# A change to a kernel

A Trainium2 kernel in raw Bass. Each change is traced through the code before it is run; then its result is given, and at the end why.

## The inputs

From the reference program:

~~~python
kernel_name = 'mk_seq_preln_d1_jaxref_r4_102af7'
~~~

The reference program's inputs, by name, type and shape:

~~~text
L0_attn_x: float32 [8, 512, 256]
L0_attn_qkv_w: float32 [768, 256]
L0_attn_out_w: float32 [256, 256]
L0_ffn_w1_w: float32 [1024, 256]
L0_ffn_w1_s: float32 [1024]
L0_ffn_w2_w: float32 [1024, 256]
L0_ffn_w2_s: float32 [1024]
L0_ffn_h1_w: float32 [1024, 1024]
L0_ffn_h1_s: float32 [1024]
L0_ffn_h2_w: float32 [1024, 1024]
L0_ffn_h2_s: float32 [1024]
L0_ffn_w3_w: float32 [256, 1024]
L0_ffn_w3_s: float32 [256]
~~~

## The kernel

This version passes the check below. Parts that the changes do not touch are left out, as marked.

~~~python
import concourse.bass as bass
from concourse import mybir
from contextlib import ExitStack
F32 = mybir.dt.float32
F32R = mybir.dt.float32r
U16 = mybir.dt.uint16
I32 = mybir.dt.int32
ALU = mybir.AluOpType
ACT = mybir.ActivationFunctionType
AX = mybir.AxisListType
P = 128
NB, SEQ, EMB = 8, 512, 256
HEADS, HD = 16, 16
HID = 1024
NT = SEQ // P
NF = EMB // P
NH = HID // P
HPT = P // HD
NGLOB = 4
SCALE = HD ** -0.5
LN_EPS = 1e-5
FAR_OFF = 3.0e38
UH = 4
UNITS = NT * HEADS // UH
GROUPS = HEADS // UH
LATER = UNITS - GROUPS
FAR = UNITS - 2 * GROUPS
KEYS = 2 * P
COLS = KEYS + NGLOB
SM_RING = 3
STAT_RING = 4
PARTS = 4
PAIRS = HEADS // 2
SPLIT_SCALE = (-SCALE, 1.0)
Q_PARTS, K_PARTS = (0, 0, 1, 1), (2, 3, 2, 3)
SAVES = PARTS
LOADS = 2 * NF
T_LAG, PV_LAG = 2, 3
HALVES = 2 * UNITS
GATED = 2 * NH
DEEP = 2 * NH
HALF = SEQ // 2
STEPS = UNITS + NT
SLOTS, SLOT = NH, HID
H1_AT, H2_AT, DN_AT, UP_AT = 0, NH, 2 * NH, 2 * NH + 2
CHUNKS = UP_AT + 4
DN_SLOTS, UP_SLOTS = (0, 1), (2, 3, 4, 5)
FIRST = {0: H1_AT, 1: H1_AT + 1, 2: UP_AT, 3: UP_AT + 1, 4: UP_AT + 2, 5: UP_AT + 3, 6: H1_AT + 6, 7: H1_AT + 7}
STAGED = [n for n in range(CHUNKS) if n not in FIRST.values()]
CHECKS = CHUNKS // 2
CHECK_AT = 4
DOWN_BANKS = (2, 3, 0, 1)
GELU_TILES = ((0, 4), (4, 6), (6, 7), (7, 8))
BEFORE = ("t0", "t1", "qk0", "qk1", "qk2", "qk3", "gs", "vg")
ROUND = ("t0", "t1", "qk0", "qk1", "qk2", "qk3", "o0", "gs", "o1", "pg0", "o2", "n0", "pg1", "n1", "n2", "o3",
         "vg", "n3")
LN1_STEPS, QK_STEP, GS_STEP = (1, 2), 3, 8
def wait(engine, semaphore, value):
    if value > 0:
        engine.wait_ge(semaphore, value)
def layer_kernel(nc, x, qkvT, outT, ffn_w, ffn_s, s3row, rope, mask, small, out):
    x_v = x.rearrange("b (t p) e -> b p t e", p=P)
    out_v = out.rearrange("b (t p) e -> b t p e", p=P)
    qk_scratch = [[nc.dram_tensor(f"qk_scratch{c % 2}{f}", (2, PAIRS // NF, P, SEQ), F32, kind="Internal").ap()
                   for f in range(NF)] for c in range(2)]
    w_scratch = nc.dram_tensor("w_scratch", (P, CHUNKS * SLOT), F32, kind="Internal").ap()
    W_UP, W_H1 = 0, 2 * NF * HID
    W_H2 = W_H1 + NH * HID
    W_DN = W_H2 + NH * HID
    def chunk_of_weights(n):
        if n < DN_AT:
            layer, m = divmod(n, NH)
            at = (W_H1, W_H2)[layer]
            return ffn_w[:, at:at + NH * HID].rearrange("p (k o) -> p k o", o=HID)[:, :, m * P:(m + 1) * P]
        if n < UP_AT:
            at = W_DN + (n - DN_AT) * SLOT
            return ffn_w[:, at:at + SLOT].rearrange("p (k o) -> p k o", o=P)
        m = 2 * (n - UP_AT)
        return ffn_w[:, W_UP:W_H1].rearrange("p (u o) -> p u o", o=HID)[:, :, m * P:(m + 2) * P]
    ctx = ExitStack()
    with ctx:
        def sem(name):
            return ctx.enter_context(nc.semaphore(name))
        base = (nc.sbuf_base + 31) // 32 * 32
        arena_bytes = (nc.sbuf_usable_end - base) // 32 * 32 - 64
        ctx.enter_context(nc.sbuf_tensor("arena", [P, arena_bytes // 4], F32))
        used = [base]
        def sb(name, shape, dt=F32, at=None):
            size = 4
            for n in shape[1:]:
                size *= n
            if at is None:
                at = used[0]
                used[0] = (at + size + 31) // 32 * 32
                assert used[0] <= base + arena_bytes, (name, used[0] - base, arena_bytes)
            return nc.alloc_sbuf_tensor_at(name, shape, dt, offset=at)
        W = sb("W", [P, SLOTS, SLOT], F32R)
# ... lines 98 to 112 left out
        Ks = sb("Ks", [P, PAIRS, SEQ], F32R)
        Qs = sb("Qs", [P, PAIRS, 2, P], F32R)
        Sm = sb("Sm", [P, SM_RING, UH, COLS])
        PT = sb("PT", [P, 2, 2, UH, P])
# ... lines 117 to 165 left out
        at = 0
# ... lines 167 to 172 left out
        assert at + UH * NGLOB + 4 * UH == small.shape[1]
        def unit_scores(n, lo=0, hi=KEYS):
            return Sm[:, n % SM_RING, :, lo:hi]
        bank = [ctx.enter_context(nc.psum_tensor(f"bank{i}", [P, 512], F32)) for i in range(8)]
        MISC = bank[6]
        consts_loaded = sem("consts_loaded")
        qkv_loaded = sem("qkv_loaded")
        attn_loaded = sem("attn_loaded")
        scratch_written = [sem(f"scratch_written{n}") for n in range(CHUNKS)]
        w_loaded = [sem(f"w_loaded{n}") for n in range(SLOTS)]
        stage_loaded = [sem(f"stage_loaded{n}") for n in range(len(STAGED) // 2)]
        x_loaded = sem("x_loaded")
        x1_loaded = sem("x1_loaded")
        y_copied = sem("y_copied")
        y_stored = sem("y_stored")
        split_saved = [[sem(f"split_saved{f}{kind}") for kind in "qk"] for f in range(NF)]
        stacked = [sem(f"stacked{t}") for t in range(NT)]
        low_added = sem("low_added")
        low_summed = sem("low_summed")
        low_found = sem("low_found")
        low_ready = sem("low_ready")
        bn1_done = sem("bn1_done")
        mv1_done = sem("mv1_done")
        ve1_done = sem("ve1_done")
        rstd1_done = sem("rstd1_done")
        xn1_done = sem("xn1_done")
        ln1_turned = sem("ln1_turned")
        xnT_done = sem("xnT_done")
        qk_done = sem("qk_done")
        cos_done = sem("cos_done")
        rot_done = sem("rot_done")
        sin_done = sem("sin_done")
# ... lines 205 to 215 left out
        v_zeroed = sem("v_zeroed")
# ... lines 217 to 221 left out
        s_done = sem("s_done")
# ... lines 223 to 257 left out
        y_done = sem("y_done")
        block = ctx.enter_context(nc.Block())
        N_CONST = 5
        def has_a(r):
            return r + 1 < NB
        def has_q(r):
            return r + 2 < NB
        def tile_at(n, lag):
            i, rest = divmod(n - lag, GROUPS)
            return i if rest == 0 and 0 <= i < NT else None
        @block.sync
        def _(sp):
            def save_split(b, f, kind):
                sp.wait_ge(split_done, 2 * NF * b + 2 * f + kind + 1)
                if b >= 2:
                    for t in range(NT):
                        sp.wait_ge(stacked[t], 16 * LOADS * (b - 1))
                rows = qk_scratch[b % 2][f][kind].rearrange("s (e a d) c -> a s e d c", e=2, a=PARTS)
                for part, source in enumerate((Q_PARTS, K_PARTS)[kind]):
                    sp.dma_start(rows[part].rearrange("s e d c -> (s e) d c"),
                                 split[:, source, :].bitcast(F32)).then_inc(split_saved[f][kind], 16)
            def load_stacks(b, t):
                if t == 0:
                    for f in range(NF):
                        for kind in range(2):
                            sp.wait_ge(split_saved[f][kind], 16 * SAVES * (b + 1))
                    wait(sp, s_done, HALVES * b)
                if t >= 2:
                    sp.wait_ge(s_done, HALVES * b + 2 * GROUPS * (t - 1))
                cols = slice(t * P, (t + 1) * P)
                for f in range(NF):
                    pairs = slice(f * PAIRS // NF, (f + 1) * PAIRS // NF)
                    for kind, dst in enumerate((Qs[:, pairs, t % 2, :], Ks[:, pairs, cols])):
                        sp.dma_start(dst.bitcast(F32),
                                     qk_scratch[b % 2][f][kind].rearrange("s p c -> p s c")[:, :, cols])\
                            .then_inc(stacked[t], 16)
            def save_weights(n):
                src = chunk_of_weights(n)
                sp.dma_start(w_scratch[:, n * SLOT:(n + 1) * SLOT].rearrange("p (k o) -> p k o", o=src.shape[2]), src)\
                    .then_inc(scratch_written[n], 16)
            def load_weights(n, slot):
                sp.wait_ge(scratch_written[n], 16)
                sp.dma_start(W[:, slot, :].bitcast(F32), w_scratch[:, n * SLOT:(n + 1) * SLOT])\
                    .then_inc(w_loaded[slot], 16)
            def stage_weights(n):
                for j in (2 * n, 2 * n + 1):
                    dst = stage_a[:, j, :] if j < 8 else stage_b[:, j - 8, :]
                    src = chunk_of_weights(STAGED[j])
                    sp.dma_start(dst.rearrange("p (k o) -> p k o", o=src.shape[2]), src)\
                        .then_inc(stage_loaded[n], 16)
            def load_x(b):
                wait(sp, rope_done, 2 * NF * b)
                sp.dma_start(x_in[:, :, :], x_v[b]).then_inc(x_loaded, 16)
            def load_x1(b):
                if b:
                    sp.wait_ge(y_copied, 16 * b)
                    sp.wait_ge(xn2_done, NT * b)
                sp.dma_start(x1[:, :, :], x_v[b]).then_inc(x1_loaded, 16)
            def store_y(b):
                for t in range(NT):
                    sp.wait_ge(y_done, NT * b + t + 1)
                    sp.dma_start(out_v[b, t], y_acc[:, t, :]).then_inc(y_stored, 16)
            def copy_x1(b):
                if b:
                    sp.wait_ge(y_stored, 16 * NT * b)
                else:
                    sp.wait_ge(low_summed, CHECKS)
                sp.wait_ge(x1_added, NT * (b + 1))
                sp.dma_start(y_acc[:, :, :], x1[:, :, :]).then_inc(y_copied, 16)
            def beside_attention(r):
                deep = max(r, 0) * DEEP
                for n in range(UNITS):
                    if r >= 0:
                        sp.wait_ge(deep_done, deep + n + 1)
                        if n < NH:
                            load_weights(H2_AT + n, n)
                        elif n - NH in DN_SLOTS:
                            load_weights(DN_AT + n - NH, n - NH)
                        elif r + 1 < NB:
                            if n - NH in UP_SLOTS:
                                load_weights(UP_AT + UP_SLOTS.index(n - NH), n - NH)
                            else:
                                load_weights(H1_AT + n - NH, n - NH)
                    if has_a(r):
                        if n == 3:
                            load_stacks(r + 1, 2)
                        if n == 7:
                            load_stacks(r + 1, 3)
                    if has_q(r):
                        if n in (4, 5, 6, 7):
                            save_split(r + 2, (n - 4) // 2, n % 2)
                        if n == 8 and r + 3 < NB:
                            load_x(r + 3)
                if has_q(r):
                    load_stacks(r + 2, 0)
                    load_stacks(r + 2, 1)
            sp.dma_start(x_in[:, :, :], x_v[0]).then_inc(x_loaded, 16)
            sp.dma_start(consts[:, :], small).then_inc(consts_loaded, 16)
            sp.dma_start(qkv_w[:, :, :], qkvT).then_inc(qkv_loaded, 16)
            sp.dma_start(cos_sin[:, :, :], rope).then_inc(attn_loaded, 16)
            sp.dma_start(msk[:, :, :], mask).then_inc(attn_loaded, 16)
            sp.dma_start(out_w[:, :, :], outT).then_inc(attn_loaded, 16)
            sp.dma_start(scales[:, :, :], ffn_s).then_inc(attn_loaded, 16)
            sp.dma_start(s3[:, :], s3row.broadcast_to([P, EMB])).then_inc(attn_loaded, 16)
            load_x1(0)
            for n in range(3):
                stage_weights(n)
            for f in range(NF):
                for kind in range(2):
                    save_split(0, f, kind)
            load_x(1)
            load_stacks(0, 0)
            load_stacks(0, 1)
            for slot in range(SLOTS):
                save_weights(FIRST[slot])
            for n in range(3, len(STAGED) // 2):
                stage_weights(n)
            for slot in range(SLOTS):
                load_weights(FIRST[slot], slot)
            beside_attention(-1)
            for n in STAGED:
                save_weights(n)
            for r in range(NB):
                if r:
                    sp.wait_ge(down_done, NT * r)
                    for slot in DN_SLOTS:
                        load_weights(H1_AT + slot, slot)
                    store_y(r - 1)
# ... lines 386 to 395 left out
        def _(pe):
            def misc_free(r, name):
# ... lines 398 to 411 left out
                done, count = {
                    "t": (xnT_done, NF * b + i + 1), "q": (rot_done, 2 * NF * b + i + 1), "g": (gs_kept, b + 1),
                    "v": (vg_kept, b + 1), "o": (x1_added, NT * a + i + 1), "p": (glob_kept, 2 * a + i + 1),
                    "n": (x2lo_done, NT * a + i + 1)}[name[0]]
                wait(pe, done, count)
            def ln1_transposes(r, half):
                b = r + 2
                misc_free(r, f"t{half}")
                for t in (2 * half, 2 * half + 1):
                    pe.wait_ge(xn1_done, NT * b + t + 1)
                    for f in range(NF):
                        mm = nc.tensor.transpose(MISC[:, f * 2 * P + t % 2 * P:f * 2 * P + (t % 2 + 1) * P],
                                                 x_in[:, t, f * P:(f + 1) * P], ident)
                mm.then_inc(ln1_turned, 1)
            def qk_projection(r, n):
                b, f, kind = r + 2, n // 2, n % 2
                misc_free(r, f"qk{n}")
                if n == 0:
                    pe.wait_ge(xnT_done, NF * (b + 1))
                col = kind * EMB + f * P
                for kk in range(NF):
                    mm = nc.tensor.matmul(MISC[:, :], qkv_w[:, kk, col:col + P], xnT[:, kk, :],
                                          start=(kk == 0), stop=(kk == NF - 1))
                mm.then_inc(qk_done, 1)
            def global_scores(r):
                b = r + 2
                misc_free(r, "gs")
                pe.wait_ge(kg_done, b + 1)
                for i in range(2):
                    for f in range(NF):
                        col = (i * NF + f) * HPT * NGLOB
                        mm = nc.tensor.matmul(MISC[:, col:col + HPT * NGLOB], q[:, f, (i + 2) * P:(i + 3) * P],
                                              Kg[:, f, :, :].rearrange("p h j -> p (h j)"), start=True, stop=True)
                mm.then_inc(g_done, 1)
            def v_projection(r):
                b = r + 2
                for t in range(NT):
                    if t < 2:
                        wait(pe, (prev_kept, cur_kept)[t], (LATER, UNITS)[t] * (b - 1))
                    else:
                        pe.wait_ge(v_kept, 2 * NT * b + 2 * (t - 1))
                    for kk in range(NF):
                        mm = nc.tensor.matmul(bank[4 + t % 2][:, 0:EMB], xnT[:, kk, t * P:(t + 1) * P],
                                              qkv_w[:, kk, 2 * EMB:3 * EMB], start=(kk == 0), stop=(kk == NF - 1))
                    mm.then_inc(v_done, 1)
                misc_free(r, "vg")
                pe.wait_ge(xg_done, b + 1)
                for kk in range(NF):
                    mm = nc.tensor.matmul(MISC[0:HEADS * NGLOB, 0:EMB],
                                          xnG[:, kk, :, :].rearrange("p h j -> p (h j)"),
                                          qkv_w[:, kk, 2 * EMB:3 * EMB], start=(kk == 0), stop=(kk == NF - 1))
                mm.then_inc(vg_done, 1)
            def scores(a, n):
                i, g = n // GROUPS, n % GROUPS
                if g == 0:
                    pe.wait_ge(stacked[i], 16 * LOADS * (a + 1))
                if n:
                    pe.wait_ge(s_free, HALVES * a + 2 * n)
                elif a:
                    pe.wait_ge(mul_done, GATED * a)
                lo = 0 if i else P
                for half in range(2):
                    for c2 in range(2):
                        rows = slice(half * PARTS * HD, (half + 1) * PARTS * HD)
                        pair = g * UH // 2 + c2
                        mm = nc.tensor.matmul(bank[2 + half][:, c2 * KEYS + lo:(c2 + 1) * KEYS],
                                              Qs[rows, pair, i % 2, :],
                                              Ks[rows, pair, i * P + lo - P:(i + 1) * P], start=True, stop=True)
                    mm.then_inc(s_done, 1)
            def turn_cur(a, n):
                pe.wait_ge(exp_done, UNITS * a + n + 1)
                if n:
                    pe.wait_ge(cur_kept, UNITS * a + n)
                else:
                    pe.wait_ge(v_kept, 2 * NT * (a + 1))
                for c in range(UH):
                    mm = nc.tensor.transpose(bank[5][:, c * P:(c + 1) * P], unit_scores(n, P)[:, c, :], ident)
                mm.then_inc(cur_turned, 1)
            def turn_prev(a, n):
                if n < GROUPS:
                    return
                wait(pe, prev_kept, LATER * a + n - GROUPS)
                for c in range(UH):
                    mm = nc.tensor.transpose(bank[4][:, c * P:(c + 1) * P], Sm[:, n % SM_RING, c, 0:P], ident)
                mm.then_inc(prev_turned, 1)
            def turn_globals(r, i):
                a = r + 1
                misc_free(r, f"pg{i}")
                pe.wait_ge(pg_done, FAR * a + GROUPS * (i + 1))
                nc.tensor.transpose(MISC[0:HEADS * NGLOB, 0:P], Pg[:, i, :, :, :, :].rearrange("p f c u j -> p (f c u j)"),
                                    ident).then_inc(glob_turned, 1)
            def weighted_values(a, n):
# ... lines 504 to 506 left out
                if i:
                    pe.wait_ge(prev_kept, LATER * a + n - GROUPS + 1)
                if g == 0:
                    wait(pe, pv_kept, NT * a + i)
                out = bank[7][:, f * P:(f + 1) * P]
                v = (v_even, v_odd)[g % 2]
# ... lines 513 to 532 left out
            def out_projection(r, i):
                a = r + 1
                misc_free(r, f"o{i}")
                pe.wait_ge(pv_kept, NT * a + i + 1)
                for f in range(NF):
                    mm = nc.tensor.matmul(MISC[:, 0:EMB], featT[:, f, i * P:(i + 1) * P], out_w[:, f, :],
                                          start=(f == 0), stop=(f == NF - 1))
                mm.then_inc(o_done, 1)
            def ln2_transposes(r, i):
                a = r + 1
                misc_free(r, f"n{i}")
                pe.wait_ge(xn2_done, NT * a + i + 1)
                for f in range(NF):
                    mm = nc.tensor.transpose(MISC[:, f * P:(f + 1) * P], xn2[:, i, f * P:(f + 1) * P], ident)
                mm.then_inc(ln2_turned, 1)
            def gated_tile(r, s, general):
                half, m = s // NH, s % NH
                if s < 4:
                    if r:
                        pe.wait_ge(y_done, NT * (r - 1) + s + 1)
                    elif s == 0:
                        pe.wait_ge(s_free, HALVES)
                else:
                    pe.wait_ge(mul_done, GATED * r + s - 3)
                if m == 0:
                    pe.wait_ge(x2lo_done, NT * r + NT // 2 * (half + 1))
                slot = UP_SLOTS[m // 2]
                if half == 0 and m % 2 == 0:
# ... lines 561 to 602 left out
            def down_tile(r, t, general):
                if t < 2:
                    if has_a(r):
                        pe.wait_ge(s_free, HALVES * (r + 2))
                    else:
                        pe.wait_ge(mul_done, GATED * (r + 1))
# ... lines 609 to 663 left out
            def beside_attention(r, general):
                for n in range(STEPS):
                    step(r, n, general)
                if has_q(r):
                    v_projection(r)
# ... lines 669 to 683 left out
            def rounds(general):
                for r in range(NB):
                    for s in range(GATED):
                        if s == 3:
                            ln2_transposes(r - 1, NT - 1)
                        gated_tile(r, s, general)
                    beside_attention(r, general)
# ... lines 691 to 695 left out
        def _(act):
            def keep_xnT(r, half):
                act.wait_ge(ln1_turned, NF * (r + 2) + half + 1)
                nc.scalar.copy(xnT[:, :, half * HALF:(half + 1) * HALF],
                               MISC[:, :].rearrange("p (f q) -> p f q", f=NF)).then_inc(xnT_done, 1)
            def split_hi(r, n):
                b, f, kind = r + 2, n // 2, n % 2
                act.wait_ge(rope_done, 2 * NF * b + n + 1)
                wait(act, split_saved[1 - f][kind], 16 * SAVES * (b + f))
                nc.scalar.activation(split[:, 2 * kind, :], (q, k)[kind][:, f, :], ACT.Copy,
                                     scale=SPLIT_SCALE[kind]).then_inc(qkhi_done, 1)
            def keep_v(r):
                b = r + 2
                if b:
                    act.wait_ge(pv_done, UNITS * b)
                else:
                    act.wait_ge(v_zeroed, 2)
                for t in range(NT):
                    act.wait_ge(v_done, NT * b + t + 1)
                    for unit, v in enumerate((v_even, v_odd)):
                        half = lambda tile: tile.rearrange("p (c u d) -> p c u d", u=2, d=HD)[:, :, unit, :]
                        nc.scalar.copy(half(v[:, t, :]), half(bank[4 + t % 2][:, 0:EMB])).then_inc(v_kept, 1)
            def exponentials(a, n):
                i, g, r = n // GROUPS, n % GROUPS, n % STAT_RING
                c0, c1 = (0 if i else P), (COLS if i > 1 else KEYS)
                act.wait_ge(s_free, HALVES * a + 2 * n + 2)
                if i > 1:
                    act.wait_ge(gs_placed, FAR * a + n - 2 * GROUPS + 1)
# ... lines 724 to 731 left out
            def keep_prev(a, n):
                act.wait_ge(prev_turned, LATER * a + n - GROUPS + 1)
                wait(act, pv_done, UNITS * a + n - 1)
                nc.scalar.copy(PT[:, n % 2, 0, :, :].rearrange("p c q -> p (c q)"), bank[4][:, :])\
                    .then_inc(prev_kept, 1)
            def keep_globals(a, i):
                act.wait_ge(glob_turned, 2 * a + i + 1)
                wait(act, pv_done, UNITS * a + (3 * GROUPS if i else 0))
                nc.scalar.copy(PgT[:, :], MISC[0:HEADS * NGLOB, 0:P]).then_inc(glob_kept, 1)
            def gelu(r, layer, part):
                m0, m1 = GELU_TILES[part]
                sums, full, hi = ((b_sum, b_act, b_hi), (a_sum, a_act, a_hi))[layer]
                act.wait_ge(sum_kept, DEEP * r + NH * layer + m1)
                nc.scalar.activation(full[:, m0:m1, :], sums[:, m0:m1, :], ACT.Gelu)
                nc.scalar.activation(hi[:, m0:m1, :], sums[:, m0:m1, :], ACT.Gelu).then_inc(gelu_done, 1)
            def keep_x2hi(a, i):
                act.wait_ge(ln2_turned, NT * a + i + 1)
                nc.scalar.copy(x2_hi[:, :, i * P:(i + 1) * P],
                               MISC[:, 0:EMB].rearrange("p (f q) -> p f q", f=NF)).then_inc(x2hi_done, 1)
# ... lines 751 to 764 left out
            CHECK_ORDER = [*range(SLOTS // 2, CHECKS), *range(SLOTS // 2)]
            def gated(r):
                def up_hi(s):
                    half, m = s // NH, s % NH
                    cols = slice(half * HALF, (half + 1) * HALF)
                    act.wait_ge(mul_done, GATED * r + s + 1)
                    nc.scalar.copy(a_hi[:, m, cols], a_act[:, m, cols]).then_inc(uphi_done, 1)
                for s in range(GATED):
                    act.wait_ge(gated_done, GATED * r + s + 1)
# ... lines 774 to 782 left out
            def beside_attention(r):
                a, with_a, with_q, with_f = r + 1, has_a(r), has_q(r), r >= 0
                for n in range(STEPS):
                    if with_q and n - 1 in LN1_STEPS:
                        keep_xnT(r, n - 1 - LN1_STEPS[0])
                    if with_q and 0 <= n - QK_STEP - 2 < 2 * NF:
                        split_hi(r, n - QK_STEP - 2)
                    if with_f and n in (NH, 2 * NH):
                        gelu(r, n // NH - 1, 3)
                    if with_a:
                        if n == 14:
                            keep_globals(a, 0)
                        if n < UNITS:
                            exponentials(a, n)
                        if GROUPS <= n - T_LAG < UNITS:
                            keep_prev(a, n - T_LAG)
                        if n == UNITS:
                            keep_x2hi(a, 0)
                        if n == UNITS + 1:
                            keep_globals(a, 1)
                        if n in (UNITS + 2, UNITS + 3):
                            keep_x2hi(a, n - UNITS - 1)
                    if with_f and n % NH == 4 and n < 2 * NH:
                        gelu(r, n // NH, 0)
                    if with_f and n % NH == 6 and n < 2 * NH:
                        gelu(r, n // NH, 1)
                    if with_f and n % NH == 7 and n < 2 * NH:
                        gelu(r, n // NH, 2)
                    if r == -1 and 0 <= n - CHECK_AT < CHECKS:
                        check_weights(CHECK_ORDER[n - CHECK_AT])
                if with_q:
                    keep_v(r)
# ... lines 815 to 825 left out
        def _(dve):
            def ln1_stats(b, t):
                if t == 0:
                    dve.wait_ge(x_loaded, 16 * (b + 1))
                nc.vector.bn_stats(bn1[:, t, :], x_in[:, t, :]).then_inc(bn1_done, 1)
                dve.wait_ge(bn1_done, NT * b + t + 1)
                nc.vector.bn_aggr(mv1[:, t, :], bn1[:, t, :]).then_inc(mv1_done, 1)
            def ln1_apply(b, t):
                dve.wait_ge(rstd1_done, NT * b + t + 1)
                nc.vector.tensor_scalar(x_in[:, t, :], x_in[:, t, :], mv1[:, t, 0:1], rstd1[:, t:t + 1],
                                        ALU.subtract, ALU.mult).then_inc(xn1_done, 1)
            def rotary(b, n):
                dst = (q, k)[n % 2][:, n // 2, :]
                dve.wait_ge(qk_done, 2 * NF * b + n + 1)
                if n >= 2:
                    dve.wait_ge(rope_done, 2 * NF * b + n - 1)
                nc.vector.tensor_tensor(dst, MISC[:, :], cos_sin[:, 0, :], ALU.mult).then_inc(cos_done, 1)
                nc.vector.stream_shuffle(rot[:, n % 2, :], MISC[:, :], [p ^ 1 for p in range(32)])\
                    .then_inc(rot_done, 1)
            def split_lo(b, n):
                f, kind = n // 2, n % 2
                dve.wait_ge(qkhi_done, 2 * NF * b + n + 1)
                nc.vector.scalar_tensor_tensor(split[:, 2 * kind + 1, :], (q, k)[kind][:, f, :], SPLIT_SCALE[kind],
                                               split[:, 2 * kind, :].bitcast(F32), ALU.mult, ALU.subtract)\
                    .then_inc(split_done, 1)
            def global_keys(b):
                dve.wait_ge(rope_done, 2 * NF * (b + 1))
                nc.vector.tensor_tensor(
                    Kg[:, :, :, :], k[:, :, 0:NGLOB].unsqueeze(2).broadcast_to([P, NF, HPT, NGLOB]),
                    headmask.unsqueeze(1).unsqueeze(3).broadcast_to([P, NF, HPT, NGLOB]), ALU.mult).then_inc(kg_done, 1)
            def keep_global_scores(b):
                dve.wait_ge(g_done, b + 1)
                wait(dve, gs_current, b)
                nc.vector.tensor_copy(Gs_next[:, :, :, :].rearrange("p i h j -> p (i h j)"),
                                      MISC[:, 0:2 * HEADS * NGLOB]).then_inc(gs_kept, 1)
                dve.wait_ge(gs_kept, b + 1)
                nc.vector.tensor_reduce(gmin_next[:, :, :].rearrange("p i h -> p (i h)"),
                                        Gs_next[:, :, :, :].rearrange("p i h j -> p (i h) j"),
                                        AX.X, ALU.min).then_inc(gmin_done, 1)
            def take_global_min(b):
                dve.wait_ge(gmin_done, b + 1)
                nc.vector.tensor_copy(gmin[:, :, :], gmin_next[:, :, :]).then_inc(gmin_current, 1)
            def keep_vg(b):
                dve.wait_ge(vg_done, b + 1)
                if b == 0:
                    dve.wait_ge(mask_made, 1)
                nc.vector.tensor_tensor(
                    Vg[:, :].rearrange("p (h d) -> p h d", d=HD),
                    MISC[0:HEADS * NGLOB, 0:EMB].rearrange("p (h d) -> p h d", d=HD),
                    vg_mask[:, :].unsqueeze(2).broadcast_to([HEADS * NGLOB, HEADS, HD]), ALU.mult).then_inc(vg_kept, 1)
            def masked_min(a, n):
                i, g, r = n // GROUPS, n % GROUPS, n % STAT_RING
                lo = 0 if i else P
                if n >= GROUPS + SM_RING:
                    dve.wait_ge(prev_turned, LATER * a + n - SM_RING - GROUPS + 1)
                elif n >= SM_RING:
                    dve.wait_ge(cur_turned, UNITS * a + n - SM_RING + 1)
                if n == 2 * GROUPS:
                    dve.wait_ge(gmin_current, a + 1)
                for half in range(2):
                    dve.wait_ge(s_done, HALVES * a + 2 * n + half + 1)
                    for c2 in range(2):
                        c = 2 * c2 + half
# ... lines 889 to 895 left out
            def inverse_sums(a, i):
                dve.wait_ge(exp_done, UNITS * a + GROUPS * (i + 1))
                wait(dve, rinv_spread, NT * a + i)
                nc.vector.reciprocal(rinv[:, :], rowsum[:, i % 2, :]).then_inc(rinv_done, 1)
            def keep_cur(a, n):
                dve.wait_ge(cur_turned, UNITS * a + n + 1)
                wait(dve, pv_done, UNITS * a + n - 1)
                nc.vector.tensor_copy(PT[:, n % 2, 1, :, :].rearrange("p c q -> p (c q)"), bank[5][:, :])\
                    .then_inc(cur_kept, 1)
            def keep_heads(a, i):
                dve.wait_ge(pv_done, UNITS * a + GROUPS * (i + 1))
                nc.vector.tensor_copy(inv_sum[:, :], bank[7][:, EMB:2 * EMB]).then_inc(inv_done, 1)
                dve.wait_ge(inv_done, NT * a + i + 1)
                nc.vector.tensor_tensor(featT[:, :, i * P:(i + 1) * P],
                                        bank[7][:, 0:EMB].rearrange("p (f q) -> p f q", f=NF),
                                        inv_sum[:, :].rearrange("p (f q) -> p f q", f=NF), ALU.mult)\
                    .then_inc(pv_kept, 1)
            def residual(a, i):
                dve.wait_ge(o_done, NT * a + i + 1)
                if i == 0:
                    dve.wait_ge(x1_loaded, 16 * (a + 1))
                nc.vector.tensor_tensor(x1[:, i, :], x1[:, i, :], MISC[:, 0:EMB], ALU.add).then_inc(x1_added, 1)
                dve.wait_ge(x1_added, NT * a + i + 1)
                nc.vector.bn_stats(bn2[:, i, :], x1[:, i, :]).then_inc(bn2_done, 1)
                dve.wait_ge(bn2_done, NT * a + i + 1)
                nc.vector.bn_aggr(mv2[:, i, :], bn2[:, i, :]).then_inc(mv2_done, 1)
            def ln2_apply(a, i):
                dve.wait_ge(rstd2_done, NT * a + i + 1)
                nc.vector.tensor_scalar(xn2[:, i, :], x1[:, i, :], mv2[:, i, 0:1], rstd2[:, i:i + 1],
                                        ALU.subtract, ALU.mult).then_inc(xn2_done, 1)
            def keep_x2lo(a, i):
                dve.wait_ge(x2hi_done, NT * a + i + 1)
                nc.vector.tensor_tensor(
                    x2_lo[:, :, i * P:(i + 1) * P], MISC[:, 0:EMB].rearrange("p (f q) -> p f q", f=NF),
                    x2_hi[:, :, i * P:(i + 1) * P].bitcast(F32), ALU.subtract).then_inc(x2lo_done, 1)
            def keep_sum(r, n):
                layer, m = n // NH, n % NH
                dve.wait_ge(deep_done, DEEP * r + n + 1)
                nc.vector.tensor_scalar((b_sum, a_sum)[layer][:, m, :], bank[n % 2][:, :],
                                        scales[:, 2 + layer, m:m + 1], None, ALU.mult).then_inc(sum_kept, 1)
            def finish_y(r, t):
                ps = bank[DOWN_BANKS[t]][:, 0:EMB]
                dve.wait_ge(down_done, NT * r + t + 1)
                nc.vector.tensor_tensor(ps, ps, s3[:, :], ALU.mult).then_inc(down_scaled, 1)
                if t == 0:
                    dve.wait_ge(y_copied, 16 * (r + 1))
                dve.wait_ge(down_scaled, NT * r + t + 1)
                nc.vector.tensor_tensor(y_acc[:, t, :], y_acc[:, t, :], ps, ALU.add).then_inc(y_done, 1)
            def low_bits():
                dve.wait_ge(low_summed, CHECKS)
                nc.vector.tensor_reduce(low_all[:, :], low_sum[:, :], AX.X, ALU.max).then_inc(low_found, 1)
                dve.wait_ge(low_added, 1)
                nc.vector.tensor_scalar(low_int[:, :], bank[0][0:1, 0:1], 0.0, None, ALU.is_lt).then_inc(low_ready, 1)
            def gated(r):
                for s in range(GATED):
                    half, m = s // NH, s % NH
                    if s == 2:
                        ln2_apply(r, NT - 1)
                    dve.wait_ge(silu_done, GATED * r + s + 1)
                    nc.vector.scalar_tensor_tensor(a_act[:, m, half * HALF:(half + 1) * HALF],
                                                   bank[DOWN_BANKS[s % 4]][:, HALF:SEQ], scales[:, 1, m:m + 1],
                                                   silu[:, s % 4, :], ALU.mult, ALU.mult).then_inc(mul_done, 1)
                    if s == 2:
                        keep_x2lo(r, NT - 1)
            def beside_attention(r):
                a, b, with_a, with_q, with_f = r + 1, r + 2, has_a(r), has_q(r), r >= 0
                for n in range(STEPS):
                    if with_f and 0 <= n - 1 < DEEP:
                        keep_sum(r, n - 1)
                    if with_q and 0 <= n - QK_STEP - 1 < 2 * NF:
                        rotary(b, n - QK_STEP - 1)
                    if with_q and n == GS_STEP + 1:
                        keep_global_scores(b)
                    if with_a:
                        if (i := tile_at(n, 7)) is not None:
                            keep_heads(a, i)
                        if n == UNITS + 1:
                            inverse_sums(a, NT - 1)
                        if n < UNITS:
                            masked_min(a, n)
                        if 0 <= n - T_LAG < UNITS:
                            keep_cur(a, n - T_LAG)
                        if n < UNITS and (i := tile_at(n, 5)) is not None:
                            inverse_sums(a, i)
                        if (i := tile_at(n, 8)) is not None:
                            residual(a, i)
                        if n == UNITS:
                            keep_x2lo(a, 0)
                        if n == UNITS + 1:
                            ln2_apply(a, 2)
                        if n in (UNITS + 2, UNITS + 3):
                            keep_x2lo(a, n - UNITS - 1)
                    if with_f and 0 <= n - DEEP - 1 < NT:
                        finish_y(r, n - DEEP - 1)
                    if with_q:
                        if n == 0:
                            for t in range(NT):
                                ln1_stats(b, t)
                        if n == 1:
                            for t in range(NT):
                                ln1_apply(b, t)
                        if 0 <= n - QK_STEP - 2 < 2 * NF:
                            split_lo(b, n - QK_STEP - 2)
                        if n == GS_STEP:
                            global_keys(b)
                        if n == UNITS:
                            take_global_min(b)
                if with_a:
                    residual(a, NT - 1)
                if with_f:
                    finish_y(r, NT - 1)
                if with_q:
                    keep_vg(b)
# ... lines 1009 to 1031 left out
        def _(pool):
            def rsqrt(b, t, mv, ve, rstd, stats, ve_done, done):
                pool.wait_ge(stats, NT * b + t + 1)
                nc.gpsimd.tensor_scalar(ve[:, t:t + 1], mv[:, t, 1:2], LN_EPS, None, ALU.add).then_inc(ve_done, 1)
                pool.wait_ge(ve_done, NT * b + t + 1)
                nc.gpsimd.tensor_tensor(rstd[:, t:t + 1], ve[:, t:t + 1], minus_half, ALU.pow).then_inc(done, 1)
            def ln1(b):
                for t in range(NT):
                    rsqrt(b, t, mv1, ve1, rstd1, mv1_done, ve1_done, rstd1_done)
            def spread_first(b):
                pool.wait_ge(xnT_done, NF * b + 1)
                wait(pool, vg_done, b)
                nc.gpsimd.tensor_copy(xnG[:, :, :, :], xnT[:, :, 0:NGLOB].unsqueeze(2).broadcast_to([P, NF, HEADS, NGLOB]))\
                    .then_inc(xg_done, 1)
            def rotary(b, n):
                dst = (q, k)[n % 2][:, n // 2, :]
                pool.wait_ge(rot_done, 2 * NF * b + n + 1)
                nc.gpsimd.tensor_tensor(rot[:, n % 2, :], rot[:, n % 2, :], cos_sin[:, 1, :], ALU.mult)\
                    .then_inc(sin_done, 1)
                pool.wait_ge(sin_done, 2 * NF * b + n + 1)
                pool.wait_ge(cos_done, 2 * NF * b + n + 1)
                nc.gpsimd.tensor_tensor(dst, dst, rot[:, n % 2, :], ALU.add).then_inc(rope_done, 1)
            def take_global_scores(b):
                pool.wait_ge(gs_kept, b + 1)
                wait(pool, gs_placed, FAR * b)
                nc.gpsimd.tensor_copy(Gs[:, :, :, :].rearrange("p i h j -> p (i h j)"),
                                      Gs_next[:, :, :, :].rearrange("p i h j -> p (i h j)")).then_inc(gs_current, 1)
            def spread_rinv(a, i):
                pool.wait_ge(rinv_done, NT * a + i + 1)
                wait(pool, pv_done, UNITS * a + GROUPS * i)
                nc.gpsimd.tensor_copy(rinv_wide[:, :, :], rinv[:, :].unsqueeze(2).broadcast_to([P, HEADS, HD]))\
                    .then_inc(rinv_spread, 1)
            def place_global(a, n):
                i, g, m = n // GROUPS, n % GROUPS, n - SM_RING
                if n == 2 * GROUPS:
                    pool.wait_ge(gs_current, a + 1)
                if m >= 2 * GROUPS:
                    pool.wait_ge(pg_done, FAR * a + m - 2 * GROUPS + 1)
                elif a:
                    pool.wait_ge(pg_done, FAR * a)
                nc.gpsimd.tensor_copy(unit_scores(n, KEYS, COLS), Gs[:, i - 2, g * UH:(g + 1) * UH, :])\
                    .then_inc(gs_placed, 1)
            def pack_global(a, n):
                i, g = n // GROUPS, n % GROUPS
                pool.wait_ge(exp_done, UNITS * a + n + 1)
                if g == 0:
                    wait(pool, glob_turned, 2 * (a - 1) + i - 1)
                nc.gpsimd.tensor_copy(Pg[:, i - 2, g // 2, :, g % 2, :], Sm[:, n % SM_RING, :, KEYS:COLS])\
                    .then_inc(pg_done, 1)
            def ln2(a, i):
                rsqrt(a, i, mv2, ve2, rstd2, mv2_done, ve2_done, rstd2_done)
                if i >= NT - 2:
                    return
                pool.wait_ge(rstd2_done, NT * a + i + 1)
                if i == 0 and a + 1 < NB:
                    pool.wait_ge(split_done, 2 * NF * (a + 2))
                    pool.wait_ge(kg_done, a + 2)
                nc.gpsimd.tensor_scalar(xn2[:, i, :], x1[:, i, :], mv2[:, i, 0:1], rstd2[:, i:i + 1],
                                        ALU.subtract, ALU.mult).then_inc(xn2_done, 1)
            def deep_lo(r, layer, part):
                hi, lo, full = ((b_hi, b_lo, b_act), (a_hi, a_lo, a_act))[layer]
                pool.wait_ge(gelu_done, 2 * len(GELU_TILES) * r + len(GELU_TILES) * layer + part + 1)
                for m in range(*GELU_TILES[part]):
                    nc.gpsimd.tensor_tensor(lo[:, m, :], full[:, m, :], hi[:, m, :].bitcast(F32), ALU.subtract)\
                        .then_inc(deep_split, 1)
            def gated(r):
                ln2(r, NT - 1)
                for s in range(GATED):
                    half, m = s // NH, s % NH
                    cols = slice(half * HALF, (half + 1) * HALF)
                    pool.wait_ge(uphi_done, GATED * r + s + 1)
                    nc.gpsimd.tensor_tensor(a_lo[:, m, cols], a_act[:, m, cols], a_hi[:, m, cols].bitcast(F32),
                                            ALU.subtract).then_inc(up_split, 1)
            def beside_attention(r):
                a, b, with_a, with_q, with_f = r + 1, r + 2, has_a(r), has_q(r), r >= 0
                for n in range(STEPS):
                    if with_f and n in (NH, 2 * NH):
                        deep_lo(r, n // NH - 1, 2)
                        deep_lo(r, n // NH - 1, 3)
                    if with_a:
                        if 2 * GROUPS <= n + 1 < UNITS:
                            place_global(a, n + 1)
                        if (i := tile_at(n, 5)) is not None:
                            spread_rinv(a, i)
                        if n < UNITS + 1 and (i := tile_at(n, 8)) is not None:
                            ln2(a, i)
                    if with_q and n == 0:
                        ln1(b)
                    if with_q and n == QK_STEP:
                        spread_first(b)
                    if with_q and 0 <= n - QK_STEP - 1 < 2 * NF:
                        rotary(b, n - QK_STEP - 1)
                    if with_f and n % NH == 5 and n < 2 * NH:
                        deep_lo(r, n // NH, 0)
                    if with_f and n % NH == 6 and n < 2 * NH:
                        deep_lo(r, n // NH, 1)
                    if with_a and 2 * GROUPS <= n - 1 < UNITS:
                        pack_global(a, n - 1)
                    if with_q and n == UNITS:
                        take_global_scores(b)
            for unit, v in enumerate((v_odd, v_even)):
                nc.gpsimd.memset(v[:, :, :].rearrange("p t (c u d) -> p (t c) u d", u=2, d=HD)[:, :, unit, :], 0.0)\
                    .then_inc(v_zeroed, 1)
            pool.wait_ge(consts_loaded, 16)
            ln1(0)
            spread_first(0)
            pool.wait_ge(attn_loaded, 16 * N_CONST)
            for n in range(2 * NF):
                rotary(0, n)
            take_global_scores(0)
            beside_attention(-1)
            for r in range(NB):
                gated(r)
                beside_attention(r)
def rope_tables(np):
    inv_freq = (np.float32(1.0) / np.float32(10000.0)
                ** (np.arange(0, HD, 2, dtype=np.float32) / np.float32(HD))).astype(np.float32)
    freqs = np.outer(np.arange(SEQ, dtype=np.float32), inv_freq).astype(np.float32)
    emb = np.concatenate([freqs, freqs], -1)
    sign = np.where(np.arange(HD) % 2 == 0, -1.0, 1.0).astype(np.float32)
    cos = np.tile(np.cos(emb).T, (HPT, 1))
    sin = np.tile((np.sin(emb) * sign).T, (HPT, 1))
    return np.ascontiguousarray(np.stack([cos, sin], 1).astype(np.float32))
def masks(np):
    qi, kj = np.arange(P)[:, None], np.arange(P)[None, :]
    before, own = np.where(kj >= qi, 0.0, FAR_OFF), np.where(kj <= qi, 0.0, FAR_OFF)
    before_1 = np.where((kj >= qi) | (kj < NGLOB), 0.0, FAR_OFF)
    window = np.stack([np.concatenate([before, own], 1), np.concatenate([before_1, own], 1)], 1).astype(np.float32)
    rows = np.arange(P)
# ... lines 1161 to 1163 left out
    pick[:NGLOB] = np.tile(np.eye(NGLOB, dtype=np.float32), (1, UH))
# ... lines 1165 to 1170 left out
def kernel(**inputs):
# ... lines 1172 to 1175 left out
    def tiled(a):
        return np.ascontiguousarray(a.reshape(-1, P, a.shape[-1]).transpose(1, 0, 2))
# ... lines 1178 to 1191 left out
    for name, a in arrays.items():
        feed[f"in_{name}"] = np.ascontiguousarray(a)
        args.append(nc.dram_tensor(f"in_{name}", a.shape, mybir.dt.from_np(a.dtype), kind="ExternalInput").ap())
    args.append(nc.dram_tensor("y", (NB, SEQ, EMB), F32, kind="ExternalOutput").ap())
# ... lines 1196 to 1199 left out
~~~

## The check

Each version is built for the chip and then run in the instruction-level simulator with its race detector on. The run must end, and the outputs must be finite and agree with the reference within bounds. A version can fail by a data race, a semaphore race, a deadlock, NaN or inf, wrong values, a read of memory that it has not written, or a refusal by the build. The simulator fills memory that was never written with NaN and refuses most reads of bytes that still belong to an earlier tile.

## Change 1, to the kernel above

~~~diff
--- before.py
+++ after.py
@@ -34,7 +34,6 @@
 SPLIT_SCALE = (-SCALE, 1.0)
 Q_PARTS, K_PARTS = (0, 0, 1, 1), (2, 3, 2, 3)
 SAVES = PARTS
-LOADS = 2 * NF
 T_LAG, PV_LAG = 2, 3
 HALVES = 2 * UNITS
 GATED = 2 * NH
@@ -186,7 +185,9 @@
         y_copied = sem("y_copied")
         y_stored = sem("y_stored")
         split_saved = [[sem(f"split_saved{f}{kind}") for kind in "qk"] for f in range(NF)]
-        stacked = [sem(f"stacked{t}") for t in range(NT)]
+        q_zeroed = sem("q_zeroed")
+        q_stacked = [sem(f"q_stacked{f}") for f in range(NF)]
+        k_stacked = [sem(f"k_stacked{f}") for f in range(NF)]
         low_added = sem("low_added")
         low_summed = sem("low_summed")
         low_found = sem("low_found")
@@ -270,27 +271,34 @@
             def save_split(b, f, kind):
                 sp.wait_ge(split_done, 2 * NF * b + 2 * f + kind + 1)
                 if b >= 2:
-                    for t in range(NT):
-                        sp.wait_ge(stacked[t], 16 * LOADS * (b - 1))
+                    if kind:
+                        sp.wait_ge(k_stacked[f], 16 * (b - 1))
+                    else:
+                        sp.wait_ge(q_stacked[f], 32 * NT * (b - 1))
                 rows = qk_scratch[b % 2][f][kind].rearrange("s (e a d) c -> a s e d c", e=2, a=PARTS)
                 for part, source in enumerate((Q_PARTS, K_PARTS)[kind]):
                     sp.dma_start(rows[part].rearrange("s e d c -> (s e) d c"),
                                  split[:, source, :].bitcast(F32)).then_inc(split_saved[f][kind], 16)
-            def load_stacks(b, t):
+            def load_queries(b, t, f):
                 if t == 0:
-                    for f in range(NF):
-                        for kind in range(2):
-                            sp.wait_ge(split_saved[f][kind], 16 * SAVES * (b + 1))
-                    wait(sp, s_done, HALVES * b)
-                if t >= 2:
-                    sp.wait_ge(s_done, HALVES * b + 2 * GROUPS * (t - 1))
-                cols = slice(t * P, (t + 1) * P)
+                    sp.wait_ge(split_saved[f][0], 16 * SAVES * (b + 1))
+                used = UNITS * b + GROUPS * (t - 1) + GROUPS // NF * (f + 1)
+                wait(sp, s_done, 2 * used)
+                pairs = slice(f * PAIRS // NF, (f + 1) * PAIRS // NF)
+                for half in range(2):
+                    rows = slice(half * PARTS * HD, (half + 1) * PARTS * HD)
+                    sp.dma_start(Qs[rows, pairs, half, :].bitcast(F32),
+                                 qk_scratch[b % 2][f][0].rearrange("s p c -> p s c")[rows, :, t * P:(t + 1) * P])\
+                        .then_inc(q_stacked[f], 16)
+            def load_keys(b, f):
+                sp.wait_ge(split_saved[f][1], 16 * SAVES * (b + 1))
+                wait(sp, s_done, HALVES * b)
+                sp.dma_start(Ks[:, f * PAIRS // NF:(f + 1) * PAIRS // NF, :].bitcast(F32),
+                             qk_scratch[b % 2][f][1].rearrange("s p c -> p s c")).then_inc(k_stacked[f], 16)
+            def load_first_stacks(b):
                 for f in range(NF):
-                    pairs = slice(f * PAIRS // NF, (f + 1) * PAIRS // NF)
-                    for kind, dst in enumerate((Qs[:, pairs, t % 2, :], Ks[:, pairs, cols])):
-                        sp.dma_start(dst.bitcast(F32),
-                                     qk_scratch[b % 2][f][kind].rearrange("s p c -> p s c")[:, :, cols])\
-                            .then_inc(stacked[t], 16)
+                    load_queries(b, 0, f)
+                    load_keys(b, f)
             def save_weights(n):
                 src = chunk_of_weights(n)
                 sp.dma_start(w_scratch[:, n * SLOT:(n + 1) * SLOT].rearrange("p (k o) -> p k o", o=src.shape[2]), src)\
@@ -327,6 +335,8 @@
             def beside_attention(r):
                 deep = max(r, 0) * DEEP
                 for n in range(UNITS):
+                    if has_a(r) and n % 2 and n < LATER:
+                        load_queries(r + 1, n // GROUPS + 1, n % GROUPS // 2)
                     if r >= 0:
                         sp.wait_ge(deep_done, deep + n + 1)
                         if n < NH:
@@ -338,19 +348,13 @@
                                 load_weights(UP_AT + UP_SLOTS.index(n - NH), n - NH)
                             else:
                                 load_weights(H1_AT + n - NH, n - NH)
-                    if has_a(r):
-                        if n == 3:
-                            load_stacks(r + 1, 2)
-                        if n == 7:
-                            load_stacks(r + 1, 3)
                     if has_q(r):
                         if n in (4, 5, 6, 7):
                             save_split(r + 2, (n - 4) // 2, n % 2)
                         if n == 8 and r + 3 < NB:
                             load_x(r + 3)
                 if has_q(r):
-                    load_stacks(r + 2, 0)
-                    load_stacks(r + 2, 1)
+                    load_first_stacks(r + 2)
             sp.dma_start(x_in[:, :, :], x_v[0]).then_inc(x_loaded, 16)
             sp.dma_start(consts[:, :], small).then_inc(consts_loaded, 16)
             sp.dma_start(qkv_w[:, :, :], qkvT).then_inc(qkv_loaded, 16)
@@ -366,8 +370,7 @@
                 for kind in range(2):
                     save_split(0, f, kind)
             load_x(1)
-            load_stacks(0, 0)
-            load_stacks(0, 1)
+            load_first_stacks(0)
             for slot in range(SLOTS):
                 save_weights(FIRST[slot])
             for n in range(3, len(STAGED) // 2):
@@ -463,8 +466,12 @@
                 mm.then_inc(vg_done, 1)
             def scores(a, n):
                 i, g = n // GROUPS, n % GROUPS
-                if g == 0:
-                    pe.wait_ge(stacked[i], 16 * LOADS * (a + 1))
+                if g % 2 == 0:
+                    pe.wait_ge(q_stacked[g // 2], 32 * (NT * a + i + 1))
+                    if i == 0:
+                        pe.wait_ge(k_stacked[g // 2], 16 * (a + 1))
+                if a == 0 and n == 0:
+                    pe.wait_ge(q_zeroed, 2)
                 if n:
                     pe.wait_ge(s_free, HALVES * a + 2 * n)
                 elif a:
@@ -472,11 +479,10 @@
                 lo = 0 if i else P
                 for half in range(2):
                     for c2 in range(2):
-                        rows = slice(half * PARTS * HD, (half + 1) * PARTS * HD)
                         pair = g * UH // 2 + c2
                         mm = nc.tensor.matmul(bank[2 + half][:, c2 * KEYS + lo:(c2 + 1) * KEYS],
-                                              Qs[rows, pair, i % 2, :],
-                                              Ks[rows, pair, i * P + lo - P:(i + 1) * P], start=True, stop=True)
+                                              Qs[:, pair, half, :],
+                                              Ks[:, pair, i * P + lo - P:(i + 1) * P], start=True, stop=True)
                     mm.then_inc(s_done, 1)
             def turn_cur(a, n):
                 pe.wait_ge(exp_done, UNITS * a + n + 1)
@@ -1132,6 +1138,12 @@
             for unit, v in enumerate((v_odd, v_even)):
                 nc.gpsimd.memset(v[:, :, :].rearrange("p t (c u d) -> p (t c) u d", u=2, d=HD)[:, :, unit, :], 0.0)\
                     .then_inc(v_zeroed, 1)
+            pool.wait_ge(v_zeroed, 2)
+            for half in range(2):
+                rows = slice((1 - half) * PARTS * HD, (2 - half) * PARTS * HD)
+                wait(pool, q_zeroed, half)
+                nc.gpsimd.memset(Qs[rows, :, half, :].bitcast(F32), 0.0).then_inc(q_zeroed, 1)
+            pool.wait_ge(q_zeroed, 2)
             pool.wait_ge(consts_loaded, 16)
             ln1(0)
             spread_first(0)
~~~

### Trace

1. Hunks in order.
- `LOADS` is removed.
- `stacked[t]` is replaced by `q_zeroed`, `q_stacked[f]`, `k_stacked[f]`: five semaphores in place of four.
- `save_split` waits on `k_stacked[f]` or `q_stacked[f]` before overwriting `qk_scratch[b % 2][f][kind]`.
- `load_stacks` becomes `load_queries` (two 64-partition DMAs into `Qs[rows, pairs, half, :]`), `load_keys` (one DMA into `Ks[:, pairs, :]`) and `load_first_stacks`.
- The sync `beside_attention` loads query tiles 1 to 3 at odd n below `LATER`, and calls `load_first_stacks(r + 2)` at the end.
- The prologue calls `load_first_stacks(0)`.
- `scores` gets new waits; both operands span 128 partitions; the third index of `Qs` is now `half`.
- GpSimd zeroes the opposite 64 rows of `Qs` through `.bitcast(F32)`.

2. Constants: NT=4, NF=2, UNITS=16, GROUPS=4, LATER=12, HALVES=32, PAIRS=8, `PARTS * HD`=64. Printed uses of `LOADS` and `stacked` lie in `save_split`, `load_stacks` and `scores`, all rewritten. The bodies of `step`, `masked_min`, `weighted_values`, `deep_quarter` and `down_tile` are partly or wholly left out and are not guessed at.

3. Who writes `Qs` before the first read? The DMA for half 0 writes rows 0:64 of slot 0, for half 1 rows 64:128 of slot 1. The memset takes `slice((1 - half) * 64, (2 - half) * 64)`: half 0 gives rows 64:128 of slot 0, half 1 rows 0:64 of slot 1, for all 8 pairs. The four pieces tile `Qs` exactly and are disjoint, so DMA and memset share no bytes. The first read is held by `pe.wait_ge(q_zeroed, 2)` at a=0, n=0; later matmuls follow on the same engine after that wait.

4. Values. The matmul for `half` contracts 128 rows; the zero rows of `Qs[:, pair, half, :]` cancel the other head's rows of `Ks`. That needs finite `Ks` there, since 0 times NaN is NaN. `load_keys` fills all 128 partitions and 512 columns of four pairs in one DMA, from scratch fully written by the four `save_split` parts. The sum equals the old 64-row product plus zeros. Output columns in `bank[2 + half]` are unchanged.

5. Does a query load overwrite `Qs` while scores still read it? Unit n uses pairs 2g and 2g+1, so g=0,1 read f=0 and g=2,3 read f=1. `used = 16b + 4(t-1) + 2(f+1)`, and each unit adds 2 to `s_done`.
- b=0, t=0: f=0 gives -2, f=1 gives 0; `wait` skips both.
- b=0, t=1, f=0: used=2, waits 4, units 0 and 1 done, the readers of pairs 0:4 in tile 0.
- b=0, t=1, f=1: used=4, waits 8, units 0 to 3.
- b=1, t=0, f=0: used=14, waits 28, units 12 and 13 of batch 0 done.
- b=1, t=0, f=1: used=16, waits 32.
- b=7, t=3, f=1: 112+8+4=124, waits 248 of the total 256.
The Trainium skill, page "TensorE: Matmul & The Clock Gate", states that matmuls start and end in program order, so the increment on the last matmul of a half covers the first. The overwrite is ordered.

6. Which loads are issued? Odd n below 12 gives (t,f): n=1 (1,0), 3 (1,1), 5 (2,0), 7 (2,1), 9 (3,0), 11 (3,1). With `load_first_stacks` that is 4 tiles per f per batch, two DMAs each, 128 per batch on `q_stacked[f]`, matching `32 * NT`. Batch 7 gets tile 0 from r=5 (`has_q(5)`) and tiles 1 to 3 from r=6 (`has_a(6)`). All eight batches are covered.

7. Can a wait on `q_stacked[f]` be met by the wrong DMA? PE waits `32 * (4a + i + 1)` at g=0 or g=2. The next load on that semaphore waits on `s_done` for the units behind that PE wait, so the count cannot be filled by later DMAs. For a=0, i=1, f=0 the wait is 64, exactly tiles 0 and 1. `k_stacked[f]` waits `16 * (a + 1)` at units 0 and 2; the next `load_keys` waits `s_done >= 32(a+1)`. Odd g inherits the wait of the unit before it.

8. The waits in `save_split(b)`, issued in round r=b-2 at n=4..7. For b=2, `q_stacked[f] >= 128` means all batch-0 loads, the last readers of `qk_scratch[0]`. At that point the sync queue has already issued later loads for batch 1: tile 0 at the end of round -1, tile 1 at n=1 and 3, tile (2,0) at n=5. Could these fill 128? Batch 1, t=0, f=0 was issued after `s_done >= 28`, which follows unit 12 and PE's wait on `q_stacked[0] >= 128`; f=1 after `s_done >= 32`, which follows unit 14's wait. So 128 was reached by batch 0 alone before any later increment, and the sync engine holds that order through `s_done`. For keys, 16 was reached before unit 0 or 2 of batch 0, and batch 1's load waited for 32. Both waits pass at once, met by the intended increments.

9. Scratch read after write. `load_queries` waits `split_saved[f][0] >= 64(b+1)` at t=0 only; tiles 1 to 3 are issued later by the same sequencer, after that wait. The next save on that semaphore is issued by the same queue after the wait. `load_keys` waits on `split_saved[f][1]`. The waits removed with `load_stacks` all reappear: `split_saved` per f and kind, `s_done` per load.

10. Deadlock? In round r≥0 the sync engine at odd n waits for scores unit n of batch r+1, then `deep_done >= deep + n + 1`. PE unit n+3 needs that load: unit 4 needs the n=1 load, unit 14 the n=11 load. The sync engine reaches n after `deep_done` for n-1 and, for n=5 and 7, after `split_done` for the saves at n=4..6. `split_lo` index j runs at DVE step j+5: save n=4 needs step 5, n=6 needs step 7. The n=5 load gates unit 8 and the n=7 load unit 10, both later than the steps they depend on; n=9 follows save 7 (step 8) and `load_x`, and gates unit 12. The old code waited on unit 3 at n=3 and unit 7 at n=7 the same way, and each printed dependency points to an earlier step. In round -1 the sync engine first issues the prologue weight loads, gated on `scratch_written` DMAs only, so unit 4 is delayed but not blocked. The exact PE placement is in `step`, left out.

11. GpSimd neighbours. The `v` memsets are closed by `pool.wait_ge(v_zeroed, 2)`, the second `Qs` memset waits `q_zeroed >= 1`, and `pool.wait_ge(q_zeroed, 2)` precedes `ln1(0)`. Each value has one possible increment.

12. Operand legality. The memsets start at partitions 64 and 0, 64 partitions each, in SBUF, fp32, which GpSimd may write. The DMAs are F32 to F32 through the bitcast, so no cast is asked of the SP queue; rows are 512 bytes contiguous. The matmul operands start at partition 0 with K=128. New is a compute engine writing an F32R tile under an F32 view that a float32r matmul then reads; the Trainium skill does not say whether the build accepts that. The value written, 0.0, needs no rounding. No SBUF or PSUM space changes.

13. Weighing. Counts on `s_done`, `q_stacked` and `k_stacked` agree for first, middle and last batches. The riskiest new access is the single-slot reload of `Qs[rows, pairs, half, :]`, closed by `wait(sp, s_done, 2 * used)` on one side and `pe.wait_ge(q_stacked[g // 2], 32 * (NT * a + i + 1))` on the other. The open risk is a build refusal of the memset in step 12, then a hang through unseen lines; neither is established by printed code. The forecast is a pass.

Verdict before the run: it passes the check (chance of passing: 66 in 100).

### Result

The version passed the check. It also gave the right result on a Trainium2 chip.

## Why change 1 passed

A near version failed with a data race:

~~~text
RaceCondition: Serialization hazard (Pool instruction with Q7 core 4 writing SBUF partitions 64-79 then Pool instruction with Q7 core 0 writing SBUF partitions 64-79): the earlier instruction is Pool instruction #6 and engine Pool is only synchronized with Pool instructions through #4 when the current instruction issues; two Q7 cores both reading, or both writing, the same 16 SBUF partitions at the same time can corrupt data and hang the Pool engine (seen on trn2 hardware). Make the Pool engine wait for the earlier instruction's completion before it issues the current one.
Earlier instruction:
[cut]
~~~

From that version to this one:

~~~diff
--- before.py
+++ after.py
@@ -1139,7 +1139,10 @@
                 nc.gpsimd.memset(v[:, :, :].rearrange("p t (c u d) -> p (t c) u d", u=2, d=HD)[:, :, unit, :], 0.0)\
                     .then_inc(v_zeroed, 1)
+            pool.wait_ge(v_zeroed, 2)
             for half in range(2):
                 rows = slice((1 - half) * PARTS * HD, (2 - half) * PARTS * HD)
+                wait(pool, q_zeroed, half)
                 nc.gpsimd.memset(Qs[rows, :, half, :].bitcast(F32), 0.0).then_inc(q_zeroed, 1)
+            pool.wait_ge(q_zeroed, 2)
             pool.wait_ge(consts_loaded, 16)
             ln1(0)
~~~

The weakest place is the start of the GpSimd stream. For half 0, `rows` is 64:128, so the new `Qs` memset starts at partition 64, right after the `v[:, :, :]` memsets.

The rule comes from the near version's message: two Q7 cores must not both write, or both read, the same 16 partitions at once. It names core 4, then core 0, on partitions 64-79. On trn2 this has been seen to corrupt data and hang the engine, as the message says; the near version was not run on a chip. The pair is likely a `v` memset (#6) and the half-0 `Qs` memset, which are different tensors. `pool.wait_ge(v_zeroed, 2)` holds the second until both `v` memsets complete. The `v` memsets needed no such wait in the first kernel, likely because both cover the same partitions, with the same core on each. `pool.wait_ge(q_zeroed, 2)` likely guards the reverse case before `ln1(0)`. Removing either `q_zeroed` wait alone: not run.

The Trainium skill, "GPSIMD Engine Reference", agrees that consecutive Pool instructions do not order the cores.

The reload of `Qs` is held by `wait(sp, s_done, 2 * used)` and `pe.wait_ge(q_stacked[g // 2], 32 * (NT * a + i + 1))`.

The trace in hindsight. Steps 5, 7 and 8 decided it, and their counts hold. Step 11 quoted the three GpSimd waits but never said what they prevent, so step 13 ranked the `Qs` reload first and missed the Q7 core hazard.

One false detail, in step 12: "rows are 512 bytes contiguous" holds for `load_queries` (128 × 4); `load_keys` rows are 512 × 4 = 2048 bytes.

Step 10 rested partly on the left-out `step`. The result settles both open doubts: the build accepts the memset through `.bitcast(F32)` on the F32R tile, and the run ends.

To carry over. When a change adds a GpSimd instruction that starts at another partition than its neighbours but overlaps their partitions, check for a completion wait before and after it, even where the tensors differ.
